# A change to a kernel

A Trainium2 kernel in raw Bass. Each change is traced through the code before it is run; then its result is given, and at the end why.

## The inputs

From the reference program:

~~~python
kernel_name = 'mk_prb_d1_jaxref_r8_658770'
_drawn_inputs = setup_inputs
def setup_inputs(seed: int=0):
    np.random.seed(seed)
    _w = jnp.asarray
    def _L0_attn_setup():
        import jax, jax.numpy as jnp
        import numpy as np
        import itertools
        B, T, C, H = (2, 256, 128, 8)
        HD = C // H
        def _head_dirs():
            signs = [-1.0, 1.0]
            tri = np.array(list(itertools.product(signs, repeat=3)), dtype=np.float32)
            tri = tri / np.linalg.norm(tri, axis=1, keepdims=True)
            return jnp.asarray(tri[:H])
        key = jax.random.key(seed)
        ks = jax.random.split(key, 5)
        w = lambda k, sh: jax.random.normal(k, sh, dtype=jnp.float32) * 0.02
        return {'x': jax.random.normal(ks[0], (B, T, C), dtype=jnp.float32), 'Wq': w(ks[1], (H * 3, C)), 'Wk': w(ks[2], (H * 3, C)), 'Wv': w(ks[3], (C, C)), 'Wo': w(ks[4], (C, C)), 'scale': jnp.asarray(1.0 / np.sqrt(3.0), dtype=jnp.float32)}
    _L0_attn_in = _L0_attn_setup()
    def _L0_ffn_setup():
        import jax, jax.numpy as jnp
        import numpy as np
        def _bitlinear(x, w_latent):
            scale = jax.lax.stop_gradient(jnp.clip(jnp.mean(jnp.abs(w_latent), axis=1, keepdims=True), 1e-05, None))
            tern = jnp.clip(jnp.round(w_latent / scale), -1.0, 1.0)
            w = w_latent + jax.lax.stop_gradient(tern - w_latent)
            return x @ (w * scale).T
        key = jax.random.key(seed)
        ks = jax.random.split(key, 6)
        dim, hidden, rank = (128, 512, 16)
        B, S = (4, 512)
        x = jax.random.normal(ks[0], (B, S, dim), dtype=jnp.float32)
        w_fc = 0.02 * jax.random.normal(ks[1], (hidden, dim), dtype=jnp.float32)
        w_proj = 0.02 * jax.random.normal(ks[2], (dim, hidden), dtype=jnp.float32)
        u = 0.02 * jax.random.normal(ks[3], (hidden, rank), dtype=jnp.float32)
        v = 0.02 * jax.random.normal(ks[4], (rank, dim), dtype=jnp.float32)
        fast_b = jax.random.normal(ks[5], (rank, rank), dtype=jnp.float32)
        gate = jnp.float32(0.05)
        return {'x': x, 'fast_b': fast_b, 'w_fc': w_fc, 'w_proj': w_proj, 'u': u, 'v': v, 'gate': gate}
    _L0_ffn_in = _L0_ffn_setup()
    _d = {'L0_attn_x': _L0_attn_in['x'], 'L0_attn_Wq': _L0_attn_in['Wq'], 'L0_attn_Wk': _L0_attn_in['Wk'], 'L0_attn_Wv': _L0_attn_in['Wv'], 'L0_attn_Wo': _L0_attn_in['Wo'], 'L0_attn_scale': _L0_attn_in['scale'], 'L0_ffn_fast_b': _L0_ffn_in['fast_b'], 'L0_ffn_w_fc': _L0_ffn_in['w_fc'], 'L0_ffn_w_proj': _L0_ffn_in['w_proj'], 'L0_ffn_u': _L0_ffn_in['u'], 'L0_ffn_v': _L0_ffn_in['v'], 'L0_ffn_gate': _L0_ffn_in['gate']}
    _x0 = _d['L0_attn_x']
    _d['L0_attn_x'] = jax.random.normal(jax.random.fold_in(jax.random.key(seed), 1), (2, 1024, 128), dtype=_x0.dtype)
    del _x0
    return _d
def setup_inputs(seed=0):
    import zlib
    import numpy as np
    out = dict(_drawn_inputs(seed))
    spreads = {}
    factors = {'L0_attn_Wq': 8.0,
     'L0_attn_Wk': 8.0,
     'L0_attn_Wv': 8.0,
     'L0_attn_Wo': 8.0,
     'L0_ffn_fast_b': 8.0,
     'L0_ffn_w_fc': 4.266,
     'L0_ffn_w_proj': 3.242,
     'L0_ffn_u': 8.0,
     'L0_ffn_v': 8.0}
    for name, (base, spread) in spreads.items():
        noise = np.random.default_rng([zlib.crc32(name.encode()), seed]).standard_normal(out[name].shape)
        drawn = base * np.exp(spread * noise) if base else spread * noise
        out[name] = jnp.asarray(drawn.astype(out[name].dtype))
    for name, factor in factors.items():
        out[name] = (out[name] * factor).astype(out[name].dtype)
    return out
~~~

## The kernel

This version passes the check below.

~~~python
import concourse.bass as bass
from concourse import mybir
from contextlib import ExitStack
import numpy as np
B, T, C, H = 2, 1024, 128, 8
HD = C // H
HID, RANK = 512, 16
P = 128
NT = B * T // P
TPB = T // P
HG = 4
G = H // HG
CH = 512
NCH = T // CH
TPC = CH // P
NC = B * G * NCH
HC = HID // P
FP = HC // 2
NPART = 3
NQ = 3 * H
MROW = 3 * NPART * NPART
NEG = -1.0e30
LN_EPS = 1e-05
MIN_SCALE = 1e-05
PSLOTS = 4
TICK, WARM = 3.41, 1.275
VB, AB = 3, 2
CID, CMASK, CSEL = 0, P, 2 * P
CDIR = CSEL + 8 * P
CONE = CDIR + NQ
CEND = CONE + 1
def constants():
    k = np.zeros((P, CEND), np.float32)
    k[:, CID:CID + P] = np.eye(P)
    k[:, CMASK:CMASK + P] = np.where(np.arange(P)[None, :] > np.arange(P)[:, None], NEG, 0.0)
    for g in range(G):
        for j in range(HG):
            for i in range(NPART):
                for n in range(NPART):
                    for d in range(3):
                        col = 32 * j + 3 * (NPART * i + n) + d
                        comp = 3 * (HG * g + j) + d
                        for side, part, row in ((0, i, comp), (1, n, NQ + comp)):
                            low = part == 2
                            at = CSEL + ((2 * side + low) * G + g) * P + col
                            k[row if low else row + 64 * part, at] = 1.0
    signs = np.array([[-1.0 if not (h >> (2 - d)) & 1 else 1.0 for d in range(3)] for h in range(H)], np.float32)
    dirs = signs / np.linalg.norm(signs, axis=1, keepdims=True)
    for h in range(H):
        k[3 * h:3 * h + 3, CDIR + 3 * h:CDIR + 3 * h + 3] = np.outer(dirs[h], dirs[h])
    for j in range(HG):
        k[32 * j + MROW:32 * j + MROW + NPART, CONE] = 1.0
    return k
def coords(c):
    return c // (G * NCH), c // NCH % G, c % NCH
def max_units(c):
    chunk = coords(c)[2]
    units = []
    for i in range(TPC * chunk, TPC * (chunk + 1)):
        for half in range(chunk + 1):
            keys = min(CH, P * (i + 1) - CH * half)
            heads = CH // keys
            units += [(i, half, h, heads, keys) for h in range(0, HG, heads)]
    return units
def steps(c):
    chunk = coords(c)[2]
    out = []
    for j in range(TPC * (chunk + 1)):
        first = max(0, P * (j - TPC * chunk))
        out.append((j, first, CH - first))
    return out
STEP0 = [sum(len(steps(k)) for k in range(c)) for c in range(NC + 1)]
LAST = B * NCH - 1
def quarter(b, chunk):
    return b * NCH + chunk
def spec(item):
    kind, c = item[0], item[1]
    behind = [(kind, c - 1)] if kind in ("var", "std", "xn", "xT", "qk", "mid", "low", "v") and c else []
    if kind == "x":
        return 0, None, "dma", 3.4 + 0.9 * c, []
    if kind in ("mix", "casts"):
        return 0, None, "dve", {"mix": 0.2, "casts": 1.1}[kind], [("x", 3)]
    if kind == "weights":
        return {"wqk": (0.4, "v", "dve", 0.15, [("mix", 0)]), "wvo": (0.3, "v", "dve", 0.4, []),
                "lora_u": (0.3, "v", "dve", 0.6, []), "lora_b": (0.9, "v", "dve", 0.6, [("weights", "lora_u")]),
                "w1": (1.8, "v", "dve", 0.6, [("weights", "lora_b"), ("ternary", 0)]),
                "w2": (0.3, "v", "dve", 0.6, [("ternary", 1)])}[c]
    if kind == "ternary":
        return 0, None, "pool", 5.0, [("signs", c)]
    if kind == "signs":
        return 0, None, "dve", 2.5, [("weights", "wvo")]
    if kind == "var":
        return 0, None, "dve", 1.6, [("x", c)] + behind
    if kind == "std":
        return 0, None, "act", 0.3, [("var", c)] + behind
    if kind == "xn":
        return 0, None, "dve", 2.1, [("std", c)] + behind
    if kind == "xT":
        return 0.22, "a", "act", 0.5, [("xn", c)] + behind
    if kind == "qk":
        return 0.86, "v", "dve", 1.2, [("xT", c), ("weights", "wqk")] + behind + \
            ([("mid", c - 2), ("low", c - 2)] if c >= 2 else [])
    if kind == "mid":
        return 0, None, "act", 0.5, [("qk", c)] + behind
    if kind == "low":
        return 0, None, "dve", 0.6, [("mid", c)] + behind
    if kind == "sel":
        return 0.86, "a", "act", 1.05, [("low", c), ("casts", 0)]
    if kind == "v":
        return 0.86, "a", "act", 0.5, [("xT", c), ("weights", "wvo")] + behind
    if kind == "load":
        b, g = c // G, c % G
        deps = [("sel", quarter(b, item[2]), g)]
        if c >= G:
            old = (c - G) * NCH + NCH - 1
            deps.append(("st", old, len(steps(old)) - 1, 1))
        return 0, None, "dma", 4.0, deps
    if kind == "ffn":
        return 1.72, "a", "act", 0.93, [("weights", "w1"), ("xT", c // FP)]
    if kind == "square":
        return 0, None, "pool", 2.4, [("ffn", c)]
    if kind == "y0":
        return 0.88, "a" if item[2] == 0 else None, None, 0, \
            [("weights", "w2")] + [("square", c * FP + j) for j in range(FP)]
    if kind == "y":
        if c == LAST:
            return 0.9, None, "dve", 0.65, [("oB", c)] + [("y0", c, n) for n in range(TPC)]
        return 4.5, "v", "dve", 0.65, [("oB", c), ("weights", "w2")] + [("square", c * FP + j) for j in range(FP)]
    if kind == "oB":
        return 0.22, "v", "dve", 0.6, [("oT", (c // NCH * G + G - 1) * NCH + c % NCH)]
    b, g, chunk = coords(c)
    if kind == "max":
        i, half, h, heads, keys = max_units(c)[item[2]]
        deps = [("load", b * G + g, chunk), ("casts", 0)] + ([("prep", c - 2)] if c >= 2 else [])
        return heads * (keys / 2400 + 0.003), "v", "dve", 0.075 * (heads if half == chunk else 1) + heads * keys / 960, deps
    if kind == "top":
        return 0, None, "dve", 0.15, [("max", c, len(max_units(c)) - 1)]
    if kind == "prep":
        return 0, None, "pool", 1.3, [("top", c)]
    if kind == "maxT":
        return 0.22, "v", "dve", 0.6, [("prep", c)]
    if kind == "st":
        step, pair = item[2:]
        n, cols = STEP0[c] + step, steps(c)[step][2]
        deps = [("maxT", c)] + [("load", b * G + g, k) for k in range(chunk + 1)]
        if n >= PSLOTS:
            deps.append(("pv",) + STEPS[n - PSLOTS])
        return 2 * (cols / 2400 + 0.003) + (0.11 if steps(c)[step][0] >= TPC * chunk else 0), "a", "act", \
            0.075 + 2 * cols / 1200, deps
    if kind == "pv":
        deps = [("st", c, item[2], 1)] + [("v", quarter(b, k)) for k in range(chunk + 1)]
        if item[2] == 0 and c >= 1:
            deps.append(("ocopy", c - 1))
        return 4 * steps(c)[item[2]][2] / 2400 + 0.06, None, None, 0, deps
    if kind == "ocopy":
        return 0, None, "act", 0.5, [("pv", c, len(steps(c)) - 1)]
    assert kind == "oT"
    return 0.22, "v", "dve", 0.8, [("ocopy", c)]
STEPS = [(c, n) for c in range(NC) for n in range(len(steps(c)))]
EXTRA = [0, 0.15, 0, 0, 0.1, 0.2, 1.0, 0, 0.45]
LEADS = {0: 0.25, 6: 0.5, 8: 0.6}
def schedule():
    maxima, values, tokens, feed = [], [], [], []
    for c in range(NC):
        units = [("max", c, u) for u in range(len(max_units(c)))]
        maxima += units[:3] + ([("maxT", c - 1)] if c else []) + units[3:] + [("top", c), ("prep", c)]
    maxima.append(("maxT", NC - 1))
    tail = []
    for c in range(NC):
        for n in range(len(steps(c))):
            values += [("st", c, n, 0), ("st", c, n, 1)]
            if n:
                values.append(("pv", c, n - 1))
            elif c:
                values += [("pv", c - 1, len(steps(c - 1)) - 1), ("ocopy", c - 1)]
            if n == 1:
                values += tail
                tail = []
            if n == 2 and c:
                values.append(("oT", c - 1))
                b, g, chunk = coords(c - 1)
                if g == G - 1:
                    tail = [("oB", quarter(b, chunk)), ("y", quarter(b, chunk))]
            if n == 3:
                values += tail
                tail = []
    c, q = NC - 1, LAST
    values += [("y0", q, 0), ("pv", c, len(steps(c)) - 1), ("ocopy", c), ("y0", q, 1), ("oT", c), ("y0", q, 2),
               ("oB", q), ("y0", q, 3), ("y", q)]
    def prologue(q):
        items = [("xT", q), ("qk", q), ("mid", q), ("low", q)]
        for g in range(G):
            items += [("sel", q, g)] + ([("load", g, q)] if q < NCH else [])
        return items + [("v", q)]
    quarters = B * NCH
    inputs = [("x", q) for q in range(quarters)] + [("mix", 0), ("weights", "wqk"), ("casts", 0), ("weights", "wvo")]
    norms = [item for q in range(quarters) for item in (("var", q), ("std", q))]
    early = [[("xn", q)] + prologue(q) for q in range(NCH)]
    tokens = [("xn", q) for q in range(NCH, quarters)] + [x for q in range(NCH, quarters) for x in prologue(q)]
    loads = [("load", k, chunk) for k in range(G, B * G) for chunk in range(NCH)]
    feed = [("signs", 0), ("ternary", 0), ("signs", 1), ("ternary", 1), ("weights", "lora_u"),
            ("weights", "lora_b"), ("weights", "w1"), ("weights", "w2")]
    for f in range(B * NCH * FP):
        feed += [("ffn", f), ("square", f)]
    order, done = [], {}
    tick = [0.0, 0.0, False]
    clock = {"pe": 0.0, "dve": 0.0, "act": 0.0, "pool": 0.0}
    banks = {"v": [0.0] * VB, "a": [0.0] * AB}
    count = {"v": 0, "a": 0}
    def start(item):
        pe, ring, reader, cost, deps = spec(item)
        if any(d not in done for d in deps):
            return None
        at = max([0.0] + [done[d] for d in deps])
        if pe:
            at = max(at, clock["pe"])
            if ring:
                at = max(at, banks[ring][count[ring] % len(banks[ring])])
        elif reader != "dma":
            at = max(at, clock[reader])
        return at
    def place(item):
        pe, ring, reader, cost, deps = spec(item)
        at = start(item)
        order.append(item)
        if pe:
            while at >= tick[0] + TICK:
                tick[:] = tick[0] + TICK, 0.0, tick[1] >= WARM
            clock["pe"] = at = at + (pe if tick[2] else 2 * pe)
            tick[1] += pe
            at += 0.2
        if reader and reader != "dma":
            at = clock[reader] = max(clock[reader], at) + cost
        elif reader:
            at += cost
        done[item] = at + 0.1
        if ring:
            banks[ring][count[ring] % len(banks[ring])] = at + 0.1
            count[ring] += 1
    streams = [maxima, values, inputs, early[0], early[1], norms, tokens, loads, feed]
    works = [sum(spec(x)[0] + spec(x)[3] for x in stream) for stream in streams]
    left = list(works)
    def late(n):
        ahead = left[1] / works[1] - left[n] / works[n]
        return EXTRA[n] + (20.0 if n in LEADS and ahead > LEADS[n] else 0.0)
    while any(streams):
        best = None
        for n, stream in enumerate(streams):
            if stream and (at := start(stream[0])) is not None:
                at += late(n)
                if best is None or at < best[0]:
                    best = (at, n)
        assert best is not None, [x[:1] for x in streams]
        item = streams[best[1]].pop(0)
        left[best[1]] -= spec(item)[0] + spec(item)[3]
        place(item)
    return order
ORDER = schedule()
VEC_UNITS = [x for x in ORDER if spec(x)[1] == "v"]
ACT_UNITS = [x for x in ORDER if spec(x)[1] == "a"]
VEC_AT = {x: n for n, x in enumerate(VEC_UNITS)}
ACT_AT = {x: n for n, x in enumerate(ACT_UNITS)}
def build(nc, x, Wq, Wk, Wv, Wo, scale, fast_b, w_fc, w_proj, u, v, gate, consts, out):
    f32, bf16 = mybir.dt.float32, mybir.dt.bfloat16
    ALU, ACT, AX = mybir.AluOpType, mybir.ActivationFunctionType, mybir.AxisListType
    ctx = ExitStack()
    with ctx:
        def sb(name, shape, dt=f32):
            return ctx.enter_context(nc.sbuf_tensor(name, shape, dt))
        def ps(name, shape):
            return ctx.enter_context(nc.psum_tensor(name, shape, f32))
        def sem(name):
            return ctx.enter_context(nc.semaphore(name))
        x_sb = sb("x_sb", [P, NT, C])
        xn = sb("xn", [P, NT, C])
        xnT = sb("xnT", [P, B * T])
        k_sb = sb("k_sb", [P, CEND])
        ident = k_sb[:, CID:CID + P]
        ident16 = sb("ident16", [P, P], bf16)
        mask16 = sb("mask16", [P, P], bf16)
        mask_row = sb("mask_row", [P, CH])
        sel16 = sb("sel16", [P, 8, P], bf16)
        Wq_sb, Wk_sb = sb("Wq_sb", [NQ, C]), sb("Wk_sb", [NQ, C])
        Wv_sb, Wo_sb = sb("Wv_sb", [P, C]), sb("Wo_sb", [P, C])
        scale_c, gate_c = sb("scale_c", [NQ, 1]), sb("gate_c", [RANK, 1])
        mix = sb("mix", [NQ, NQ])
        wqkT = sb("wqkT", [P, 2 * NQ])
        wvoT = sb("wvoT", [P, 2, P])
        wfc_sb, wpj_sb = sb("wfc_sb", [P, HC, C]), sb("wpj_sb", [P, HID])
        u_sb, v_sb = sb("u_sb", [P, HC, RANK]), sb("v_sb", [RANK, C])
        fb_sb = sb("fb_sb", [RANK, RANK])
        loraB, uT = sb("loraB", [RANK, HID]), sb("uT", [RANK, HID])
        fc_sc, pj_sc = sb("fc_sc", [P, 3, HC]), sb("pj_sc", [P, 3])
        w1T, w2T = sb("w1T", [P, HID]), sb("w2T", [P, HC, C])
        stats, mv = sb("stats", [P, NT, 6]), sb("mv", [P, NT, 2])
        var, std, rstd, nwt = sb("var", [P, NT]), sb("std", [P, NT]), sb("rstd", [P, NT]), sb("nwt", [P, NT])
        Pr = sb("Pr", [P, PSLOTS, HG, CH])
        res = sb("res", [2 * NQ, 2, CH])
        part_hm, part_lo = sb("part_hm", [P, B * T], bf16), sb("part_lo", [2 * NQ, B * T], bf16)
        Qr, Kr = sb("Qr", [P, G, B * T], bf16), sb("Kr", [P, G, B * T], bf16)
        Kz = sb("Kz", [P, G, HG, T], bf16)
        V = sb("V", [P, NT, H, 32])
        r2 = sb("r2", [P, HC, B * T])
        tern = sb("tern", [P, 2, 2, HC, C])
        pm = sb("pm", [P, 2, 2, TPC, HG])
        nmax, nres = sb("nmax", [P, 2, TPC, HG]), sb("nres", [P, TPC, HG])
        M16 = sb("M16", [P, 2, TPC, HG, 32], bf16)
        oT = sb("oT", [P, 2, CH])
        inv = sb("inv", [P, 2, TPC, HG])
        on = sb("on", [P, 2, TPC, G, HG, HD])
        onT = sb("onT", [P, 2, CH])
        y_sb = xn
        vbank = [ps(f"vbank{i}", [P, CH]) for i in range(VB)]
        abank = [ps(f"abank{i}", [P, 2, CH]) for i in range(AB)]
        obank = ps("obank", [P, CH])
        ld_x = [sem(f"ld_x{i}") for i in range(4)]
        ld_id, ld_k, ld_qk, ld_vo, ld_fc, ld_pj, ld_lora = (
            sem(n) for n in ("ld_id", "ld_k", "ld_qk", "ld_vo", "ld_fc", "ld_pj", "ld_lora"))
        v_full, v_free, a_full, a_free = (sem(n) for n in ("v_full", "v_free", "a_full", "a_free"))
        kz_ready = [[sem(f"kz_ready{g}{n}") for n in range(NCH)] for g in range(G)]
        o_copied = sem("o_copied")
        dve_chain, pool_chain = sem("dve_chain"), sem("pool_chain")
        mix_ready, casts_ready, heads_zero, parts_zero, ones_ready, m_zero = (
            sem(n) for n in ("mix_ready", "casts_ready", "heads_zero", "parts_zero", "ones_ready", "m_zero"))
        var_ready, std_ready, xn_ready = sem("var_ready"), sem("std_ready"), sem("xn_ready")
        hi_ready, mid_ready, lo_ready = sem("hi_ready"), sem("mid_ready"), sem("lo_ready")
        fc_signs, pj_signs, w1_ready, w2_ready = (sem(n) for n in ("fc_signs", "pj_signs", "w1_ready", "w2_ready"))
        r2_ready, maxima_ready, prep_ready, pv_done, stored = (
            sem(n) for n in ("r2_ready", "maxima_ready", "prep_ready", "pv_done", "stored"))
        last_full, last_summed = sem("last_full"), sem("last_summed")
        block = ctx.enter_context(nc.Block())
        @block.sync
        def _(sp):
            xv = x.rearrange("b (n p) c -> p (b n) c", p=P)
            ov = out.rearrange("b (n p) c -> p (b n) c", p=P)
            def load_tokens(q):
                sp.dma_start(x_sb[:, TPC * q:TPC * (q + 1), :], xv[:, TPC * q:TPC * (q + 1), :]).then_inc(ld_x[q], 16)
            load_tokens(0)
            load_tokens(1)
            sp.dma_start(k_sb[:, P:CEND], consts[:, P:CEND]).then_inc(ld_k, 16)
            load_tokens(2)
            load_tokens(3)
            sp.dma_start(Wv_sb[:, :], Wv).then_inc(ld_vo, 16)
            sp.dma_start(Wo_sb[:, :], Wo).then_inc(ld_vo, 16)
            sp.dma_start(wfc_sb[:, :, :], w_fc.rearrange("(j p) c -> p j c", p=P)).then_inc(ld_fc, 16)
            sp.dma_start(wpj_sb[:, :], w_proj).then_inc(ld_pj, 16)
            sp.dma_start(u_sb[:, :, :], u.rearrange("(j p) r -> p j r", p=P)).then_inc(ld_lora, 16)
            sp.dma_start(v_sb[:, :], v).then_inc(ld_lora, 16)
            sp.dma_start(fb_sb[:, :], fast_b).then_inc(ld_lora, 16)
            sp.dma_start(gate_c[:, :], gate.to_broadcast([RANK, 1])).then_inc(ld_lora, 16)
            sp.wait_ge(heads_zero, 1)
            for item in ORDER:
                if item[0] == "load":
                    _, k, chunk = item
                    b, g = k // G, k % G
                    sp.wait_ge(a_free, ACT_AT[("sel", quarter(b, chunk), g)] + 1)
                    if k >= G:
                        c = (k - G) * NCH + NCH - 1
                        sp.wait_ge(a_full, ACT_AT[("st", c, len(steps(c)) - 1, 1)] + 1)
                    for h in range(HG):
                        r = slice(32 * h, 32 * h + 32)
                        sp.dma_start(Kz[r, g, h, chunk * CH:(chunk + 1) * CH],
                                     Kr[r, g, b * T + chunk * CH:b * T + (chunk + 1) * CH]
                                     ).then_inc(kz_ready[g][chunk], 16)
                elif item[0] == "y":
                    if item[1] < LAST:
                        sp.wait_ge(v_free, VEC_AT[item] + 1)
                    else:
                        sp.wait_ge(last_summed, 1)
                    t0 = item[1] * TPC
                    sp.dma_start(ov[:, t0:t0 + TPC, :], y_sb[:, t0:t0 + TPC, :]).then_inc(stored, 16)
            sp.wait_ge(stored, 16 * B * NCH)
        @block.gpsimd
        def _(pool):
            chain = [0]
            def link(ins):
                chain[0] += 1
                ins.then_inc(pool_chain, 1)
                pool.wait_ge(pool_chain, chain[0])
            nc.gpsimd.memset(part_hm[:, :].bitcast(f32), 0.0).then_inc(parts_zero, 1)
            nc.gpsimd.memset(Kz[:, :, :, :].rearrange("p g h t -> p (g h t)").bitcast(f32), 0.0).then_inc(heads_zero, 1)
            nc.gpsimd.memset(V[:, :, :, HD:32], 1.0).then_inc(ones_ready, 1)
            nc.gpsimd.memset(M16[:, :, :, :, :].rearrange("p s n h r -> p (s n h r)").bitcast(f32), 0.0
                             ).then_inc(m_zero, 1)
            pool.wait_ge(m_zero, 1)
            wp = wpj_sb[:, :].rearrange("p (j c) -> p j c", j=HC)
            ternaries = ((wfc_sb[:, :, :], fc_sc[:, 0, :, None].to_broadcast([P, HC, C]), fc_signs, w1_ready),
                         (wp, pj_sc[:, 0:1, None].to_broadcast([P, HC, C]), pj_signs, w2_ready))
            for item in ORDER:
                if item[0] == "ternary":
                    w, sc, signs, ready = ternaries[item[1]]
                    pool.wait_ge(signs, 2)
                    above, below = tern[:, item[1], 0, :, :], tern[:, item[1], 1, :, :]
                    link(nc.gpsimd.tensor_tensor(above, above, below, ALU.subtract))
                    link(nc.gpsimd.tensor_tensor(below, above, w, ALU.subtract))
                    link(nc.gpsimd.tensor_tensor(below, below, w, ALU.add))
                    nc.gpsimd.tensor_tensor(w, below, sc, ALU.mult).then_inc(ready, 1)
                elif item[0] == "square":
                    f = item[1]
                    q, j = f // FP, 2 * (f % FP)
                    r = r2[:, j:j + 2, q * CH:(q + 1) * CH]
                    pool.wait_ge(a_free, ACT_AT[("ffn", f)] + 1)
                    nc.gpsimd.tensor_tensor(r, r, r, ALU.mult).then_inc(r2_ready, 1)
                elif item[0] == "prep":
                    c = item[1]
                    s = c % 2
                    pool.wait_ge(maxima_ready, c + 1)
                    if c >= 2:
                        pool.wait_ge(v_full, VEC_AT[("maxT", c - 2)] + 1)
                    neg = nmax[:, s, :, :]
                    m = [M16[:, s, :, :, MROW + k] for k in range(NPART)]
                    link(nc.gpsimd.tensor_copy(m[0], neg))
                    link(nc.gpsimd.tensor_tensor(nres[:, :, :], neg, m[0], ALU.subtract))
                    link(nc.gpsimd.tensor_copy(m[1], nres[:, :, :]))
                    nc.gpsimd.tensor_tensor(m[2], nres[:, :, :], m[1], ALU.subtract).then_inc(prep_ready, 1)
                    pool.wait_ge(prep_ready, c + 1)
        @block.vector
        def _(dve):
            chain = [0]
            def link(ins):
                chain[0] += 1
                ins.then_inc(dve_chain, 1)
                dve.wait_ge(dve_chain, chain[0])
            def filled(unit):
                dve.wait_ge(v_full, VEC_AT[unit] + 1)
                return vbank[VEC_AT[unit] % VB]
            link(nc.vector.memset(mask_row[:, :], 0.0))
            for item in ORDER:
                kind = item[0]
                if kind == "var":
                    q = item[1]
                    dve.wait_ge(ld_x[q], 16)
                    for n in range(TPC * q, TPC * (q + 1)):
                        last = nc.vector.bn_stats(stats[:, n, :], x_sb[:, n, :])
                    link(last)
                    for n in range(TPC * q, TPC * (q + 1)):
                        last = nc.vector.bn_aggr(mv[:, n, :], stats[:, n, :])
                    link(last)
                    s = slice(TPC * q, TPC * (q + 1))
                    nc.vector.tensor_scalar(var[:, s], mv[:, s, 1], LN_EPS, None, ALU.add).then_inc(var_ready, 1)
                elif kind == "mix":
                    dve.wait_ge(ld_qk, 48)
                    dve.wait_ge(ld_id, 16)
                    dve.wait_ge(ld_k, 16)
                    nc.vector.scalar_tensor_tensor(out=mix[:, :], in0=k_sb[0:NQ, CID:CID + NQ],
                                                   scalar=scale_c[:, 0:1], in1=k_sb[0:NQ, CDIR:CDIR + NQ],
                                                   op0=ALU.mult, op1=ALU.add).then_inc(mix_ready, 1)
                elif kind == "xn":
                    q = item[1]
                    s = slice(TPC * q, TPC * (q + 1))
                    dve.wait_ge(std_ready, q + 1)
                    link(nc.vector.reciprocal(rstd[:, s], std[:, s]))
                    link(nc.vector.tensor_tensor(nwt[:, s], rstd[:, s], rstd[:, s], ALU.mult))
                    link(nc.vector.tensor_tensor(nwt[:, s], nwt[:, s], var[:, s], ALU.mult))
                    link(nc.vector.tensor_scalar(nwt[:, s], nwt[:, s], -0.5, 1.5, ALU.mult, ALU.add))
                    link(nc.vector.tensor_tensor(rstd[:, s], rstd[:, s], nwt[:, s], ALU.mult))
                    for n in range(TPC * q, TPC * (q + 1)):
                        last = nc.vector.tensor_scalar(xn[:, n, :], x_sb[:, n, :], mv[:, n, 0:1], rstd[:, n:n + 1],
                                                       ALU.subtract, ALU.mult)
                    last.then_inc(xn_ready, 1)
                elif kind == "casts":
                    dve.wait_ge(ld_id, 16)
                    dve.wait_ge(ld_k, 16)
                    for dst, src in ((ident16[:, :], k_sb[:, CID:CID + P]), (mask16[:, :], k_sb[:, CMASK:CMASK + P]),
                                     (sel16[:, :, :], k_sb[:, CSEL:CDIR].rearrange("p (s c) -> p s c", c=P))):
                        nc.vector.tensor_copy(dst, src).then_inc(casts_ready, 1)
                    link(nc.vector.tensor_copy(mask_row[:, CH - P:CH], k_sb[:, CMASK:CMASK + P]))
                elif kind == "weights":
                    src = filled(item)
                    if item[1] == "wqk":
                        ins = nc.vector.tensor_copy(wqkT[:, :], src[:, 0:2 * NQ])
                    elif item[1] == "wvo":
                        ins = nc.vector.tensor_copy(wvoT[:, :, :], src[:, 0:2 * P].rearrange("p (k c) -> p k c", c=P))
                    elif item[1] == "lora_u":
                        ins = nc.vector.tensor_copy(uT[:, :], src[0:RANK, :])
                    elif item[1] == "lora_b":
                        ins = nc.vector.tensor_scalar(loraB[:, :], src[0:RANK, :], gate_c[:, 0:1], None, ALU.mult)
                    elif item[1] == "w1":
                        ins = nc.vector.tensor_copy(w1T[:, :], src[:, :])
                    else:
                        ins = nc.vector.tensor_copy(w2T[:, :, :], src[:, :].rearrange("p (j c) -> p j c", j=HC))
                    ins.then_inc(v_free, 1)
                elif kind == "qk":
                    q = item[1]
                    cols = slice(q * CH, (q + 1) * CH)
                    src = filled(item)
                    dve.wait_ge(hi_ready, q + 1)
                    if q >= 2:
                        dve.wait_ge(mid_ready, q - 1)
                        dve.wait_ge(lo_ready, q - 1)
                    nc.vector.tensor_tensor(res[:, q % 2, :], src[0:2 * NQ, :], part_hm[0:2 * NQ, cols],
                                            ALU.subtract).then_inc(v_free, 1)
                elif kind == "low":
                    q = item[1]
                    cols = slice(q * CH, (q + 1) * CH)
                    dve.wait_ge(mid_ready, q + 1)
                    nc.vector.tensor_tensor(part_lo[:, cols], res[:, q % 2, :], part_hm[64:64 + 2 * NQ, cols],
                                            ALU.subtract).then_inc(lo_ready, 1)
                elif kind == "signs":
                    if item[1] == 0:
                        dve.wait_ge(ld_fc, 16)
                        link(nc.vector.tensor_reduce(out=fc_sc[:, 1, :], in_=wfc_sb[:, :, :], op=ALU.add, axis=AX.X,
                                                     apply_absolute_value=True))
                        link(nc.vector.tensor_scalar(fc_sc[:, 0, :], fc_sc[:, 1, :], 1.0 / C, MIN_SCALE,
                                                     ALU.mult, ALU.max))
                        nc.vector.tensor_scalar(fc_sc[:, 1, :], fc_sc[:, 0, :], 0.5, None, ALU.mult)
                        link(nc.vector.tensor_scalar(fc_sc[:, 2, :], fc_sc[:, 0, :], -0.5, None, ALU.mult))
                        for k, op in enumerate((ALU.is_gt, ALU.is_lt)):
                            nc.vector.tensor_tensor(tern[:, 0, k, :, :], wfc_sb[:, :, :],
                                                    fc_sc[:, 1 + k, :, None].to_broadcast([P, HC, C]),
                                                    op).then_inc(fc_signs, 1)
                    else:
                        dve.wait_ge(ld_pj, 16)
                        link(nc.vector.tensor_reduce(out=pj_sc[:, 1:2], in_=wpj_sb[:, :], op=ALU.add, axis=AX.X,
                                                     apply_absolute_value=True))
                        link(nc.vector.tensor_scalar(pj_sc[:, 0:1], pj_sc[:, 1:2], 1.0 / HID, MIN_SCALE,
                                                     ALU.mult, ALU.max))
                        nc.vector.tensor_scalar(pj_sc[:, 1:2], pj_sc[:, 0:1], 0.5, None, ALU.mult)
                        link(nc.vector.tensor_scalar(pj_sc[:, 2:3], pj_sc[:, 0:1], -0.5, None, ALU.mult))
                        for k, op in enumerate((ALU.is_gt, ALU.is_lt)):
                            nc.vector.tensor_scalar(tern[:, 1, k, :, :].rearrange("p j c -> p (j c)"), wpj_sb[:, :],
                                                    pj_sc[:, 1 + k:2 + k], None, op).then_inc(pj_signs, 1)
                elif kind == "max":
                    c = item[1]
                    i, half, h0, heads, keys = max_units(c)[item[2]]
                    if item[2] == 0 and c >= 2:
                        dve.wait_ge(prep_ready, c - 1)
                    src = filled(item)
                    if half < coords(c)[2]:
                        last = nc.vector.tensor_reduce(out=pm[:, c % 2, half, i % TPC, h0:h0 + 1], in_=src[:, 0:keys],
                                                       op=ALU.max, axis=AX.X, negate=True)
                    else:
                        for n in range(heads):
                            s_n = src[:, n * keys:(n + 1) * keys]
                            last = nc.vector.tensor_tensor_reduce(
                                out=s_n, in0=s_n,
                                in1=mask_row[:, CH - keys:CH], scale=1.0, scalar=NEG, op0=ALU.add, op1=ALU.max,
                                accum_out=pm[:, c % 2, half, i % TPC, h0 + n:h0 + n + 1])
                    last.then_inc(v_free, 1)
                elif kind == "top":
                    c = item[1]
                    dve.wait_ge(v_free, VEC_AT[("max", c, len(max_units(c)) - 1)] + 1)
                    if coords(c)[2]:
                        ins = nc.vector.scalar_tensor_tensor(out=nmax[:, c % 2, :, :], in0=pm[:, c % 2, 1, :, :],
                                                             scalar=-1.0, in1=pm[:, c % 2, 0, :, :],
                                                             op0=ALU.mult, op1=ALU.min)
                    else:
                        ins = nc.vector.tensor_scalar(nmax[:, c % 2, :, :], pm[:, c % 2, 0, :, :], -1.0, None, ALU.mult)
                    ins.then_inc(maxima_ready, 1)
                elif kind == "maxT":
                    b, g, chunk = coords(item[1])
                    q = Qr[:, g, b * T + chunk * CH:b * T + (chunk + 1) * CH]
                    src = filled(item)
                    nc.vector.tensor_tensor(q, src[:, :], q, ALU.add).then_inc(v_free, 1)
                elif kind == "oT":
                    c = item[1]
                    b, g, chunk = coords(c)
                    o = filled(item)[:, :].rearrange("p (n h r) -> p n h r", n=TPC, h=HG)
                    link(nc.vector.reciprocal(inv[:, c % 2, :, :], o[:, :, :, HD]))
                    if b and g == 0:
                        dve.wait_ge(v_full, VEC_AT[("oB", quarter(b - 1, chunk))] + 1)
                    nc.vector.tensor_tensor(on[:, chunk, :, g, :, :], o[:, :, :, 0:HD],
                                            inv[:, c % 2, :, :, None].to_broadcast([P, TPC, HG, HD]),
                                            ALU.mult).then_inc(v_free, 1)
                elif kind == "oB":
                    src = filled(item)
                    nc.vector.tensor_copy(onT[:, item[1] % NCH, :], src[:, :]).then_inc(v_free, 1)
                elif kind == "y":
                    t0 = item[1] * TPC
                    if item[1] < LAST:
                        src, done = filled(item)[:, :], v_free
                    else:
                        dve.wait_ge(last_full, 1)
                        src, done = abank[ACT_AT[("y0", LAST, 0)] % AB][:, 0, :], last_summed
                    nc.vector.tensor_tensor(y_sb[:, t0:t0 + TPC, :], src.rearrange("p (n c) -> p n c", n=TPC),
                                            x_sb[:, t0:t0 + TPC, :], ALU.add).then_inc(done, 1)
        @block.scalar
        def _(act):
            def filled(unit):
                act.wait_ge(a_full, ACT_AT[unit] + 1)
                return abank[ACT_AT[unit] % AB]
            act.dma_start(k_sb[:, CID:CID + P], consts[:, CID:CID + P]).then_inc(ld_id, 16)
            act.dma_start(scale_c[:, :], scale.to_broadcast([NQ, 1])).then_inc(ld_qk, 16)
            act.dma_start(Wq_sb[:, :], Wq).then_inc(ld_qk, 16)
            act.dma_start(Wk_sb[:, :], Wk).then_inc(ld_qk, 16)
            for item in ORDER:
                kind = item[0]
                if kind == "std":
                    s = slice(TPC * item[1], TPC * (item[1] + 1))
                    act.wait_ge(var_ready, item[1] + 1)
                    nc.scalar.activation(std[:, s], var[:, s], ACT.Sqrt).then_inc(std_ready, 1)
                elif kind == "xT":
                    src = filled(item)
                    nc.scalar.copy(xnT[:, item[1] * CH:(item[1] + 1) * CH], src[:, 0, :]).then_inc(a_free, 1)
                elif kind == "qk":
                    q = item[1]
                    act.wait_ge(v_full, VEC_AT[item] + 1)
                    if q == 0:
                        act.wait_ge(parts_zero, 1)
                    nc.scalar.copy(part_hm[0:2 * NQ, q * CH:(q + 1) * CH],
                                   vbank[VEC_AT[item] % VB][0:2 * NQ, :]).then_inc(hi_ready, 1)
                elif kind == "mid":
                    q = item[1]
                    cols = slice(q * CH, (q + 1) * CH)
                    act.wait_ge(v_free, VEC_AT[("qk", q)] + 1)
                    nc.scalar.copy(part_hm[64:64 + 2 * NQ, cols], res[:, q % 2, :]).then_inc(mid_ready, 1)
                elif kind == "sel":
                    _, q, g = item
                    cols = slice(q * CH, (q + 1) * CH)
                    src = filled(item)
                    nc.scalar.copy(Qr[:, g, cols], src[:, 0, :])
                    nc.scalar.activation(Kr[:, g, cols], src[:, 1, :], ACT.Identity,
                                         bias=k_sb[:, CONE:CONE + 1]).then_inc(a_free, 1)
                elif kind == "v":
                    q = item[1]
                    src = filled(item)
                    if q == 0:
                        act.wait_ge(ones_ready, 1)
                    nc.scalar.copy(V[:, q * TPC:(q + 1) * TPC, :, 0:HD],
                                   src[:, 0, :].rearrange("p (n h d) -> p n h d", h=H, d=HD)).then_inc(a_free, 1)
                elif kind == "ffn":
                    q, j = item[1] // FP, 2 * (item[1] % FP)
                    src = filled(item)
                    nc.scalar.activation(r2[:, j:j + 2, q * CH:(q + 1) * CH], src[:, :, :],
                                         ACT.Relu).then_inc(a_free, 1)
                elif kind == "st":
                    _, c, step, pair = item
                    n = STEP0[c] + step
                    cols = steps(c)[step][2]
                    if n >= PSLOTS and pair == 0:
                        act.wait_ge(pv_done, n - PSLOTS + 1)
                    src = filled(item)
                    nc.scalar.activation(Pr[:, n % PSLOTS, 2 * pair:2 * pair + 2, 0:cols], src[:, :, 0:cols],
                                         ACT.Exp).then_inc(a_free, 1)
                elif kind == "ocopy":
                    c = item[1]
                    act.wait_ge(pv_done, STEP0[c + 1])
                    if c >= 2:
                        act.wait_ge(v_full, VEC_AT[("oT", c - 2)] + 1)
                    nc.scalar.copy(oT[:, c % 2, :], obank[:, :]).then_inc(o_copied, 1)
        @block.tensor
        def _(pe):
            def empty(unit):
                if unit in VEC_AT:
                    n = VEC_AT[unit]
                    if n >= VB:
                        pe.wait_ge(v_free, n - VB + 1)
                    return vbank[n % VB]
                n = ACT_AT[unit]
                if n >= AB:
                    pe.wait_ge(a_free, n - AB + 1)
                return abank[n % AB]
            def vec_read(unit):
                pe.wait_ge(v_free, VEC_AT[unit] + 1)
            def act_read(unit):
                pe.wait_ge(a_free, ACT_AT[unit] + 1)
            def hidden_part(o, q, n):
                t = (q * TPC + n) * P
                for j in range(HC):
                    nc.tensor.matmul(o[:, n * P:(n + 1) * P], r2[:, j, t:t + P], w2T[:, j, :],
                                     start=j == 0 and (n == 0 or q < LAST), stop=False)
            for item in ORDER:
                kind = item[0]
                if kind == "weights":
                    o = empty(item)
                    if item[1] == "wqk":
                        pe.wait_ge(ld_id, 16)
                        pe.wait_ge(ld_qk, 48)
                        pe.wait_ge(mix_ready, 1)
                        nc.tensor.matmul(o[:, 0:NQ], Wq_sb[:, :], mix[:, :], start=True, stop=True)
                        last = nc.tensor.matmul(o[:, NQ:2 * NQ], Wk_sb[:, :], k_sb[0:NQ, CID:CID + NQ],
                                                start=True, stop=True)
                    elif item[1] == "wvo":
                        pe.wait_ge(ld_vo, 32)
                        nc.tensor.transpose(o[:, 0:P], Wv_sb[:, :], ident)
                        last = nc.tensor.transpose(o[:, P:2 * P], Wo_sb[:, :], ident)
                    elif item[1] == "lora_u":
                        pe.wait_ge(ld_lora, 64)
                        for j in range(HC):
                            last = nc.tensor.transpose(o[0:RANK, j * P:(j + 1) * P], u_sb[:, j, :], ident)
                    elif item[1] == "lora_b":
                        vec_read(("weights", "lora_u"))
                        last = nc.tensor.matmul(o[0:RANK, :], fb_sb[:, :], uT[:, :], start=True, stop=True)
                    elif item[1] == "w1":
                        pe.wait_ge(w1_ready, 1)
                        vec_read(("weights", "lora_b"))
                        for j in range(HC):
                            nc.tensor.matmul(o[:, j * P:(j + 1) * P], wfc_sb[:, j, :], ident, start=True, stop=False)
                            last = nc.tensor.matmul(o[:, j * P:(j + 1) * P], v_sb[:, :], loraB[:, j * P:(j + 1) * P],
                                                    start=False, stop=True)
                    else:
                        pe.wait_ge(w2_ready, 1)
                        for j in range(HC):
                            last = nc.tensor.transpose(o[:, j * P:(j + 1) * P], wpj_sb[:, j * P:(j + 1) * P], ident)
                    last.then_inc(v_full, 1)
                elif kind == "xT":
                    q = item[1]
                    o = empty(item)
                    pe.wait_ge(xn_ready, q + 1)
                    if q == 0:
                        pe.wait_ge(ld_id, 16)
                    for n in range(TPC):
                        last = nc.tensor.transpose(o[:, 0, n * P:(n + 1) * P], xn[:, q * TPC + n, :], ident)
                    last.then_inc(a_full, 1)
                elif kind == "qk":
                    q = item[1]
                    o = empty(item)
                    act_read(("xT", q))
                    vec_read(("weights", "wqk"))
                    nc.tensor.matmul(o[0:2 * NQ, :], wqkT[:, :], xnT[:, q * CH:(q + 1) * CH], start=True,
                                     stop=True).then_inc(v_full, 1)
                elif kind == "sel":
                    _, q, g = item
                    cols = slice(q * CH, (q + 1) * CH)
                    o = empty(item)
                    pe.wait_ge(casts_ready, 3)
                    pe.wait_ge(mid_ready, q + 1)
                    pe.wait_ge(lo_ready, q + 1)
                    for side in range(2):
                        nc.tensor.matmul(o[:, side, :], sel16[:, 2 * side * G + g, :], part_hm[:, cols],
                                         start=True, stop=False)
                        last = nc.tensor.matmul(o[:, side, :], sel16[0:2 * NQ, (2 * side + 1) * G + g, :],
                                                part_lo[:, cols], start=False, stop=True)
                    last.then_inc(a_full, 1)
                elif kind == "v":
                    q = item[1]
                    o = empty(item)
                    act_read(("xT", q))
                    vec_read(("weights", "wvo"))
                    for n in range(TPC):
                        t = slice((q * TPC + n) * P, (q * TPC + n + 1) * P)
                        last = nc.tensor.matmul(o[:, 0, n * P:(n + 1) * P], xnT[:, t], wvoT[:, 0, :],
                                                start=True, stop=True)
                    last.then_inc(a_full, 1)
                elif kind == "ffn":
                    q, j = item[1] // FP, 2 * (item[1] % FP)
                    o = empty(item)
                    vec_read(("weights", "w1"))
                    act_read(("xT", q))
                    for k in range(2):
                        last = nc.tensor.matmul(o[:, k, :], w1T[:, (j + k) * P:(j + k + 1) * P],
                                                xnT[:, q * CH:(q + 1) * CH], start=True, stop=True)
                    last.then_inc(a_full, 1)
                elif kind == "max":
                    c = item[1]
                    b, g, chunk = coords(c)
                    i, half, h0, heads, keys = max_units(c)[item[2]]
                    if item[2] == 0:
                        act_read(("sel", quarter(b, chunk), g))
                        pe.wait_ge(kz_ready[g][chunk], 16 * HG * (b + 1))
                    o = empty(item)
                    q0 = b * T + i * P
                    for n in range(heads):
                        last = nc.tensor.matmul(o[:, n * keys:(n + 1) * keys],
                                                Qr[:, g, q0:q0 + P], Kz[:, g, h0 + n, half * CH:half * CH + keys],
                                                start=True, stop=True)
                    last.then_inc(v_full, 1)
                elif kind == "maxT":
                    c = item[1]
                    o = empty(item)
                    pe.wait_ge(prep_ready, c + 1)
                    for n in range(TPC):
                        last = nc.tensor.matmul(o[:, n * P:(n + 1) * P],
                                                M16[:, c % 2, n, :, :].rearrange("p j r -> p (j r)"), ident16[:, :],
                                                start=True, stop=True)
                    last.then_inc(v_full, 1)
                elif kind == "st":
                    _, c, step, pair = item
                    b, g, chunk = coords(c)
                    j, first, cols = steps(c)[step]
                    o = empty(item)
                    if step == 0 and pair == 0:
                        vec_read(("maxT", c))
                    q0 = b * T + chunk * CH + first
                    for n in range(2):
                        diag = j >= TPC * chunk
                        last = nc.tensor.matmul(o[:, n, 0:cols], Kz[:, g, 2 * pair + n, j * P:(j + 1) * P],
                                                Qr[:, g, q0:q0 + cols], start=True, stop=not diag)
                        if diag:
                            last = nc.tensor.matmul(o[:, n, 0:P], mask16[:, :], ident16[:, :],
                                                    start=False, stop=True)
                    last.then_inc(a_full, 1)
                elif kind == "pv":
                    _, c, step = item
                    b, g, chunk = coords(c)
                    j, first, cols = steps(c)[step]
                    n = STEP0[c] + step
                    if step == 0:
                        act_read(("v", quarter(b, chunk)))
                        if c:
                            pe.wait_ge(o_copied, c)
                    act_read(("st", c, step, 1))
                    for h in range(HG):
                        last = nc.tensor.matmul(obank[32 * h:32 * h + 32, first:CH],
                                                V[:, b * TPB + j, HG * g + h, :], Pr[:, n % PSLOTS, h, 0:cols],
                                                start=step == 0, stop=step == len(steps(c)) - 1)
                    last.then_inc(pv_done, 1)
                elif kind == "oT":
                    c = item[1]
                    o = empty(item)
                    pe.wait_ge(o_copied, c + 1)
                    for n in range(TPC):
                        last = nc.tensor.transpose(o[:, n * P:(n + 1) * P], oT[:, c % 2, n * P:(n + 1) * P], ident)
                    last.then_inc(v_full, 1)
                elif kind == "oB":
                    b, chunk = item[1] // NCH, item[1] % NCH
                    o = empty(item)
                    vec_read(("oT", (b * G + G - 1) * NCH + chunk))
                    for n in range(TPC):
                        last = nc.tensor.transpose(o[:, n * P:(n + 1) * P],
                                                   on[:, chunk, n, :, :, :].rearrange("p g h d -> p (g h d)"), ident)
                    last.then_inc(v_full, 1)
                elif kind == "y0":
                    _, q, n = item
                    if n == 0:
                        last_bank = empty(item)[:, 0, :]
                        vec_read(("weights", "w2"))
                        pe.wait_ge(r2_ready, (q + 1) * FP)
                    hidden_part(last_bank, q, n)
                elif kind == "y":
                    q = item[1]
                    o = last_bank if q == LAST else empty(item)
                    vec_read(("oB", q))
                    vec_read(("weights", "w2"))
                    pe.wait_ge(r2_ready, (q + 1) * FP)
                    for n in range(TPC):
                        if q < LAST:
                            hidden_part(o, q, n)
                        last = nc.tensor.matmul(o[:, n * P:(n + 1) * P], onT[:, q % NCH, n * P:(n + 1) * P],
                                                wvoT[:, 1, :], start=False, stop=q < LAST or n == TPC - 1)
                    last.then_inc(last_full if q == LAST else v_full, 1)
_INS = ["L0_attn_x", "L0_attn_Wq", "L0_attn_Wk", "L0_attn_Wv", "L0_attn_Wo", "L0_attn_scale", "L0_ffn_fast_b",
        "L0_ffn_w_fc", "L0_ffn_w_proj", "L0_ffn_u", "L0_ffn_v", "L0_ffn_gate"]
def kernel(**inputs):
    import numpy as _np
    import concourse.bacc as _bacc
    from concourse import mybir as _mybir
    from concourse.bass_utils import run_bass_kernel_spmd as _run
    nc = _bacc.Bacc("TRN2", target_bir_lowering=False, num_devices=1)
    arrays, args = {}, []
    for name in _INS:
        a = _np.ascontiguousarray(inputs[name])
        if a.ndim == 0:
            a = a.reshape(1, 1)
        arrays[f"in_{name}"] = a
        args.append(nc.dram_tensor(f"in_{name}", a.shape, _mybir.dt.from_np(a.dtype), kind="ExternalInput").ap())
    k = constants()
    arrays["in_consts"] = k
    args.append(nc.dram_tensor("in_consts", k.shape, _mybir.dt.float32, kind="ExternalInput").ap())
    args.append(nc.dram_tensor("out_y", (B, T, C), _mybir.dt.float32, kind="ExternalOutput").ap())
    build(nc, *args)
    r = _run(nc, [arrays], core_ids=[0])
    return r.results[0]["out_y"]
~~~

## The check

Each version is built for the chip and then run in the instruction-level simulator with its race detector on. The run must end, and the outputs must be finite and agree with the reference within bounds. A version can fail by a data race, a semaphore race, a deadlock, NaN or inf, wrong values, a read of memory that it has not written, or a refusal by the build. The simulator fills memory that was never written with NaN and refuses most reads of bytes that still belong to an earlier tile.

## Change 1, to the kernel above

~~~diff
--- before.py
+++ after.py
@@ -157,8 +157,8 @@
     assert kind == "oT"
     return 0.22, "v", "dve", 0.8, [("ocopy", c)]
 STEPS = [(c, n) for c in range(NC) for n in range(len(steps(c)))]
-EXTRA = [0, 0.15, 0, 0, 0.1, 0.2, 1.0, 0, 0.45]
-LEADS = {0: 0.25, 6: 0.5, 8: 0.6}
+EXTRA = [0.35, 0.45, -0.65, -0.65, 0.35, 0.45, 0.15, 0.4, 0.55]
+LEADS = {0: 0.25, 6: 0.88, 8: 0.98}
 def schedule():
     maxima, values, tokens, feed = [], [], [], []
     for c in range(NC):
~~~

### Trace

1. The single hunk changes `EXTRA` and `LEADS`, which are read only by `late(n)`. Streams: 0 maxima, 1 values, 2 inputs, 3 early[0], 4 early[1], 5 norms, 6 tokens, 7 loads, 8 feed. No instruction, wait or shape changes. `ORDER`, `VEC_AT`, `ACT_AT` and the bank indices `n % VB`, `n % AB` change.

2. Shifts relative to stream 0. Old: 0, .15, 0, 0, .1, .2, 1.0, 0, .45. New, minus .35: 0, .10, -1.0, -1.0, 0, .10, -0.2, .05, .20. Inputs and early[0] move 1.0 forward and tokens 1.2 forward. The +20 penalty on tokens and feed now starts at a lead of .88 and .98, so both can run almost to their end ahead of values. Order inside a stream is fixed, and `start` returns None until all deps are placed.

3. Does a counting semaphore lose its order? `xn_ready` and `std_ready`: ("xn",1) has `behind` ("xn",0), and ("xn",2) has ("xn",1). The same holds for qk, mid and low (`hi_ready`, `mid_ready`, `lo_ready`). `r2_ready`, `maxima_ready`, `prep_ready`, `pv_done` and `o_copied` each come from one stream. `kz_ready[g][chunk]`: load k=2+g depends on the last st of chunk (k-G)*2+1, which depends on the loads of k-G, so 64 precedes 128. Counts still name the same events.

4. Can a wait point forward in `ORDER` and deadlock? Waits compared with deps:
- qk waits `mid_ready >= q-1`, with deps ("mid",c-2), ("low",c-2).
- max waits `prep_ready >= c-1`, with dep ("prep",c-2).
- prep waits maxT c-2, and ocopy waits oT c-2; both are earlier in their own streams.
- oT waits oB of batch b-1, earlier in values.
- `act_read(("sel", ...))` in max is reached through ("load", b*G+g, chunk).
- Ring waits name unit n-3 or n-2, earlier by construction.

The DMA waits (`ld_fc`, `ld_pj`, `ld_lora`, `ld_vo`) are met by loads SP issues before its first wait. Pool's four memsets precede its loop.

5. ("y0", LAST, 0) is an "a" unit that increments neither `a_full` nor `a_free`. Any "a" unit after it would wait on a wrong count. Its deps are squares 6 and 7, hence all ffn and xT 3. It stands after every st, and the last st of c=7 needs load (3,1), hence sel(3,1). sel(3,0) precedes that in tokens. ("v",3) follows sel(3,1) in tokens; pv(5,0) depends on ("v",2) and ("v",3) and precedes y0 in values. y0 remains last.

6. Waits done only once or on one item. `ld_id` on PE: wqk and xT(0) wait for it, while the `wvo` transposes read `ident` after only `ld_vo`. wvo follows wqk in the inputs stream, so PE has already waited. lora_u follows ("signs",0), which depends on wvo. `gate_c` in lora_b: `filled` rests on PE's `ld_lora >= 64`. `parts_zero` at qk 0 and `ones_ready` at v 0 come first by `behind`. `mask_row` in max: dep ("casts",0), whose last copy is linked. `k_sb[:, CONE]` on ACT rests on PE's `casts_ready >= 3`.

7. `y_sb = xn`: does y(q) overwrite `xn` tiles that xT(q) still reads? y(q) depends on squares, ffn, then xT(q), and PE runs `act_read(("xT", q))` in ffn before y's matmuls. y writes only quarter q, so early xn(2), xn(3) touch disjoint tiles.

8. The qk bank is read by ACT, then by DVE behind `hi_ready >= q+1`, and freed by DVE's `v_free`. `res[:, q % 2]`: qk 2 rewrites slot 0 after `mid_ready >= 1` and `lo_ready >= 1`. Running tokens early is the case these lines cover.

9. Same-engine reuse under the new interleave:
- `nwt[:, s]` and `rstd[:, s]` are disjoint per q.
- `inv[:, c % 2]` is rewritten at c+2. oT(c)'s multiply increments `v_free`. Between oT(c) and oT(c+2) lie many v units, and a later `filled` rests on PE's `v_free` wait, which is beyond oT(c) once three units intervene. For c=2,4 these are oT(3), oB, y and maxT units. For c=0,2 they are oT(1) plus maxT and max units of later chunks, whose placement depends on the schedule; st(2,0) needs maxT(2), and ocopy, `o_copied` and `vec_read(("maxT", c))` add further chains.
- `pm[:, c % 2]` and `nmax` are guarded by `prep_ready >= c-1`.
- `onT[:, q % 2]`: oB(2) is filled after PE's y(0) matmuls, which complete in order.
- `Qr`, `Kr` columns are per quarter. `Kz` reloads wait `a_full` of the last st, and the maxima of that chunk precede it via maxT.

10. PSUM bits: ring units open with `start=True` or a transpose, whichever bank they get. The y0 abank is held alone until y(LAST); oT and oB use vbanks.

11. No wait was found that rests on the old interleave. The least explicit access is the `inv` rewrite in step 9, ordered through ring waits and further chains. The riskiest moved access is qk 2 and 3 rewriting `res`, closed by `dve.wait_ge(mid_ready, q - 1)` and `dve.wait_ge(lo_ready, q - 1)`. The version should pass.

Verdict before the run: it passes the check (chance of passing: 88 in 100).

### Result

The version failed with a data race.

~~~text
RaceCondition: Serialization hazard (Vector (DVE) instruction with SBUF inputs in different quadrants then Vector (DVE) read through the second SBUF read interface): the earlier instruction is DVE instruction #186 and engine DVE is only synchronized with DVE instructions through #185 when the current instruction issues; the earlier instruction's two SBUF tensor inputs start in different quadrants (groups of 32 partitions), the current one has two SBUF tensor inputs or may run in a two-port perf mode (trn2: and reads a quadrant of the earlier one's second input), and the engine does not wait until it is empty before any instruction after the earlier one, the current one included: it can hang.
Earlier instruction:
I-504 : DVE TensorTensor wait:S[mid_ready]>=4 out=[dt.bfloat16@part_lo_set+1536:[[2048, 48], [1, 512]]] in=[dt.float32@res_set+512:[[1024, 48], [1, 512]], dt.bfloat16@part_hm_set+132608:[[2048, 48], [1, 512]]] op=AluOpType.subtract  update:S[lo_ready]++1
Current instruction:
I-506 : DVE TensorScalarPtr wait:S[v_free]>=49 out=[dt.float32@nmax_set+16:[[32, 128], [1, 16]]] in=[dt.float32@pm_set+48:[[64, 128], [1, 16]], -1, dt.float32@pm_set+32:[[64, 128], [1, 16]]] op0=AluOpType.mult reverse0=False op1=AluOpType.min reverse1=False apply_transpose=False is_tensor_scalar_addr=False is_scalar_tensor_tensor=True is_tensor_tensor_scan=False negate_second_output=False  update:S[maxima_ready]++1
~~~

## Trying a fix

The message names a hang hazard. DVE #186 is `low` of q = 3: it waits `mid_ready` >= 4 and reads `res` at partition 0 and `part_hm` at partition 64, so its two SBUF inputs start in quadrants 0 and 2. The next instruction is `top` of c = 1, which reads two `pm` tensors over 128 partitions. Its `v_free` >= 49 counts 38 max units, `maxT` 0, four `qk` and six `weights`; the last max unit is #185, before `low`. Thus nothing waits for #186. The `EXTRA` and `LEADS` lines let tokens put `low` between that max unit and `top`. A repair can make DVE wait for `low` itself, whatever follows it. A wait on `lo_ready` right after `low` does so for all four quarters; a wait in `top` would cover one follower. No other Vector instruction has this pair of inputs.

~~~diff
--- before.py
+++ after.py
@@ -497,4 +497,5 @@
                     nc.vector.tensor_tensor(part_lo[:, cols], res[:, q % 2, :], part_hm[64:64 + 2 * NQ, cols],
                                             ALU.subtract).then_inc(lo_ready, 1)
+                    dve.wait_ge(lo_ready, q + 1)
                 elif kind == "signs":
                     if item[1] == 0:
~~~

Only `low` increments `lo_ready`, once per quarter in order, so `q + 1` names exactly the subtract just issued, and DVE waits for it before any follower. The wait needs nothing that comes later, so it adds no deadlock, and the other readers of `lo_ready` keep their counts. No storage changes. The remaining risk is a second hazard of the new interleave that this stop hid; the recount of bank, `inv` and `res` reuse found none. Chance of passing: 90 in 100.

The patched version passed the check.

The pass confirms that the wait satisfies this hazard check and brings up no second fault in this order; the patched version was not run on a chip. The patch cures the fault for each `low`, whatever follows it. It gives up the overlap of `low` with the next DVE instruction and leaves `EXTRA` and `LEADS` as changed. `dve.wait_ge(lo_ready, q - 1)` in `qk` is now redundant. No other place needs mending.

## Why change 1 failed

The Trainium skill, "VectorE: DVE Perf Modes", gives the deciding rule: on trn2 such a pair can hang when the second reads of both share a quadrant and no wait on the first, drain or held instruction comes between. `top` starts in quadrant 0, like `res` and `part_lo`, so it is not held.

In the passing kernel likely only the order protected each `low`, by a held instruction, a covering wait or followers that do not read a shared quadrant through the second read interface; that order is not printed.

The trace in hindsight. No step examined the partitions of `low`'s operands or its DVE successor. Step 9, "Same-engine reuse under the new interleave", checked only rewrites of the same bytes; step 11 concluded "No wait was found that rests on the old interleave" and so missed a place with no wait at all. The assumption was that DVE neighbours with disjoint data need no ordering. The slice `64:64 + 2 * NQ` is printed, and `dve.wait_ge(lo_ready, q - 1)` in `qk` names only `low` 0 and 1, and runs only at `qk` 2 and 3. Step 2 had noted tokens moving 1.2 forward, which can give `low` 2 and 3 new neighbours among `max` and `top`.

Step 11 also called `qk` 2 and 3 rewriting `res` the riskiest moved access; the one that failed was `low` 3. Step 5 holds: pv of c = 5 has b = 1, chunk 1, so its dependence on ("v",2) and ("v",3) is right. The trace named no second fault; its `inv` doubt concerns lines that the patched version keeps unchanged.

To carry over. When a change only reorders a raw Bass schedule, list every DVE instruction whose two SBUF inputs start in different quadrants and check in the new order that a wait on it, a drain or a held instruction comes on DVE no later than the first instruction whose second SBUF read shares a quadrant with its own. A wait placed right after it settles this for every order; without one, a reordering can expose the hang pair.
